# A change to a kernel

A Trainium2 kernel in raw Bass. Each change is traced through the code before it is run; then its result is given, and at the end why.

## The inputs

From the reference program:

~~~python
kernel_name = 'mk_adaln_ffn_d1_seqx_r8_3a8685'
~~~

The reference program's inputs, by name, type and shape:

~~~text
x: float32 [32, 32, 512]
itok_B_0_23: int32 [32]
L0_cond_W: float32 [512, 512]
L0_cond_b: float32 [512]
L0_cond_lora_As: float32 [32, 512, 16]
L0_cond_lora_Bs: float32 [32, 16, 512]
L0_ffn_router_w: float32 [512, 16]
L0_ffn_router_b: float32 [16]
L0_ffn_router_bias: float32 [16]
L0_ffn_ew1: float32 [16, 512, 128]
L0_ffn_eb1: float32 [16, 128]
L0_ffn_ew2: float32 [16, 512, 128]
L0_ffn_eb2: float32 [16, 128]
L0_ffn_ew3: float32 [16, 128, 512]
L0_ffn_eb3: float32 [16, 512]
L0_ffn_sw1: float32 [512, 256]
L0_ffn_sb1: float32 [256]
L0_ffn_sw2: float32 [512, 256]
L0_ffn_sb2: float32 [256]
L0_ffn_sw3: float32 [256, 512]
L0_ffn_sb3: float32 [512]
~~~

## The kernel

This version passes the check below. Parts that the changes do not touch are left out, as marked.

~~~python
from contextlib import ExitStack
import concourse.bass as bass
from concourse import mybir
F32 = mybir.dt.float32
F32R = mybir.dt.float32r
I32 = mybir.dt.int32
U32 = mybir.dt.uint32
BF16 = mybir.dt.bfloat16
ALU = mybir.AluOpType
ACT = mybir.ActivationFunctionType
AX = mybir.AxisListType
P = 128
SEQS, SEQ_LEN, DIM = 32, 32, 512
T = SEQS * SEQ_LEN
TILES = T // P
KC = DIM // P
SLOTS, RANK = 32, 16
LORA_SCALE = 32 / RANK
SEQ_PER_GROUP = P // RANK
COLS, QUARTER = 32, P // 32
GROUPS_L = SEQS * RANK // P
GT = T // GROUPS_L
E, INTER, SHARED = 16, 128, 256
GROUPS, PER_GROUP, LIM, K = 4, 4, 2, 2
PAIRS = 4
TOP = 8
BLOCKS = (K * T + E * (P - 1)) // P
FULL = K * T // P
BPAD = 32
W12 = KC * 2 * INTER
IC = SHARED // P
HALF = T // 2
XCHUNKS = GROUPS_L + 1
WARM_UP = 16
LOW_ON_PE = (5, 6, 7)
STACK = 96
BIG = 3.0e38
UNROLL = 4
AHEAD = UNROLL + 2
XT_RING = 4
EXPERTS_PER_LOAD = 4
ARENA_KIB = 180
LOOP_END = BLOCKS - BLOCKS % UNROLL
DRAINED = BLOCKS - LOOP_END
Y_RING = UNROLL
LOOP_AT, LEFT_AT, LOW_AT = range(BPAD, BPAD + 3)
STORED_AT, LOW_STORED_AT = BPAD + 4, BPAD + 4 + Y_RING
LOW_BLOCKS = (K * T - T) // P
UPPER_W12 = E // 2 * W12
assert E // 2 == TILES == 2 * GROUPS_L
assert K <= LIM and 2 * PAIRS == TILES and P == 1 << 7
assert LOOP_END == 28 and DRAINED == UNROLL - 1 == 3 and FULL % UNROLL == 0
def program(nc, x, xT, seq_slot, condWT, cond_b, lora, router_w, router_b, router_bias,
            w12, b12, w3, b3s, sw12, sb12, sw3, out):
    xt_rows = nc.dram_tensor("xt_rows", (T, DIM), F32, kind="Internal").ap()
    y_rows = nc.dram_tensor("y_rows", (K * T + BLOCKS * P, DIM), F32, kind="Internal").ap()
    with ExitStack() as ctx:
        def sb(name, shape, dt=F32):
            return ctx.enter_context(nc.sbuf_tensor(name, shape, dt))
        def sem(name):
            return ctx.enter_context(nc.semaphore(name))
        bank = [ctx.enter_context(nc.psum_tensor(f"bank{i}", [P, 512], F32)) for i in range(8)]
        rw_raw = sb("rw_raw", [P, KC, E])
        rw_split = sb("rw_split", [P, KC, 2, E], F32R)
        b3s_raw = sb("b3s_raw", [STACK, DIM])
        b3s_split = sb("b3s_split", [STACK, DIM], F32R)
        condb_sb = sb("condb_sb", [P, DIM])
        rbias_sb = sb("rbias_sb", [P, E])
        sb12_sb = sb("sb12_sb", [P, 2, IC])
        lh_at = -(-nc.sbuf_base // 32) * 32
        sb("lh_area", [P, 3 * GT])
        lhT_sb = nc.alloc_sbuf_tensor_at("lhT_sb", [P, GT], F32, offset=lh_at)
        lhT_split = (nc.alloc_sbuf_tensor_at("lhT_h", [P, GT], F32R, offset=lh_at + 4 * GT),
                     nc.alloc_sbuf_tensor_at("lhT_l", [P, GT], F32R, offset=lh_at + 8 * GT))
        gate = nc.alloc_sbuf_tensor_at("gate", [P, TILES, STACK], F32, offset=lh_at)
        arena_at = nc.sbuf_base
        sb("arena", [P, ARENA_KIB * 256])
        def at(kib, name, shape, dt=F32):
            return nc.alloc_sbuf_tensor_at(name, shape, dt, offset=arena_at + kib * 1024)
        xT_split = [(at(32 + 8 * g, f"xT_h{g}", [P, 2, KC, P], F32R), at(36 + 8 * g, f"xT_l{g}", [P, 2, KC, P], F32R))
                    for g in range(GROUPS_L)]
        w12_sb = at(0, "w12_sb", [P, E * W12])
        low_sb = at(0, "low_sb", [P, UPPER_W12 + TILES * DIM])
        high_sb = at(16, "high_sb", [P, TILES, DIM])
        diag = at(48, "diag", [P, len(LOW_ON_PE), P])
        condW_split = at(64, "condW_h", [P, KC, DIM], F32R), at(72, "condW_l", [P, KC, DIM], F32R)
        xT_raw = at(80, "xT_raw01", [P, 2, 2, KC, P])
        xT_raw2 = at(164, "xT_raw2", [P, 2, KC, P])
        condW_raw = at(88, "condW_raw", [P, KC, DIM])
        sw12_raw = at(88, "sw12_raw", [P, 2, KC, SHARED])
        w3_sb = at(64, "w3_sb", [P, E * DIM])
        xtT_split = [(at(96, "xtT_h0", [P, KC, HALF], F32R), at(104, "xtT_l0", [P, KC, HALF], F32R)),
                     (at(112, "xtT_h1", [P, KC, HALF], F32R), at(120, "xtT_l1", [P, KC, HALF], F32R))]
        b12_sb = at(96, "b12_sb", [P, E * 2 * INTER])
        x_sb = at(112, "x_sb", [P, TILES, DIM])
        sw12_split = at(128, "sw12_h", [P, 2, KC, SHARED], F32R), at(136, "sw12_l", [P, 2, KC, SHARED], F32R)
        xgT_sb = at(128, "xgT_sb", [P, 2, KC, P])
        y_ring = at(132, "y_ring01", [P, 2, DIM]), at(176, "y_ring23", [P, 2, DIM])
        pre_sb = at(136, "pre_sb", [P, 2, 2 * INTER])
        gl_sb = at(138, "gl_sb", [P, 2, INTER])
        h_sb = at(139, "h_sb", [P, 2, INTER])
        hT_sb = at(140, "hT_sb", [P, 2, P])
        sw3_raw = at(144, "sw3_raw", [P, IC, DIM])
# ... lines 104 to 115 left out
        sg_sb = at(176, "sg_sb", [P, 2, HALF])
        ident = sb("ident", [P, P])
        ones = sb("ones", [P, P])
        upper_b = sb("upper_b", [P, P], BF16)
# ... lines 120 to 141 left out
        pick = sb("pick", [P, TILES, K], U32)
        val = sb("val", [P, K, TILES])
        tmp = sb("tmp", [P, TILES, E])
        red = sb("red", [P, TILES])
        red2 = sb("red2", [P, TILES])
        sel = sb("sel", [P, K, TILES, E])
        chosen = sb("chosen", [P, TILES, E], BF16)
        gateT = sb("gateT", [STACK, T], F32R)
        padded_i = sb("padded_i", [P, E], I32)
        padded = sb("padded", [P, E], I32)
# ... lines 152 to 178 left out
        slot_no = sb("slot_no", [P, BPAD])
        seq_in, small_in, x_in, b12_in, sw3_in = (
            sem("seq_in"), sem("small_in"), sem("x_in"), sem("b12_in"), sem("sw3_in"))
        condW_in = [sem(f"condW_in{k}") for k in range(KC)]
        xT_in = [sem(f"xT_in{c}") for c in range(XCHUNKS)]
# ... lines 184 to 196 left out
        logits_done, shifted, exp_done, dve_step = sem("logits_done"), sem("shifted"), sem("exp_done"), sem("dve_step")
        chosen_ready, counts_done, ranks_done, onehots_ready, slots_done = (
            sem("chosen_ready"), sem("counts_done"), sem("ranks_done"), sem("onehots_ready"), sem("slots_done"))
        hs_hi, hs_done, sw3_hi, sw3_done = sem("hs_hi"), sem("hs_done"), sem("sw3_hi"), sem("sw3_done")
        b3s_in, b3s_hi, b3s_done, gate_ones = sem("b3s_in"), sem("b3s_hi"), sem("b3s_done"), sem("gate_ones")
        ahead_read, low_known, low_stored = sem("ahead_read"), sem("low_known"), sem("low_stored")
        left_ready, blk_hit_ready, blk_tok_ready, slot_row_ready = (
            sem("left_ready"), sem("blk_hit_ready"), sem("blk_tok_ready"), sem("slot_row_ready"))
        slot_tok_ready, eid_ready, gate_ready, gateT_done, gateT_copied = (
            sem("slot_tok_ready"), sem("eid_ready"), sem("gate_ready"), sem("gateT_done"), sem("gateT_copied"))
        sh_gate_done, sh_up_done, sh_silu, sh_hidden = (
            sem("sh_gate_done"), sem("sh_up_done"), sem("sh_silu"), sem("sh_hidden"))
        gathered = [sem(f"gathered{s}") for s in range(4)]
        xg_turned, xgT_copied, a_done, pre_ready, act_ready, h_ready = (
            sem("xg_turned"), sem("xgT_copied"), sem("a_done"), sem("pre_ready"), sem("act_ready"), sem("h_ready"))
        h_turned, hT_copied, y_done, y_copied = sem("h_turned"), sem("hT_copied"), sem("y_done"), sem("y_copied")
        y_scattered = [sem(f"y_scattered{s}") for s in range(Y_RING)]
        shared_done, acc_shared = sem("shared_done"), sem("acc_shared")
        diag_ready = sem("diag_ready")
        low_in = sem("low_in")
        high_in = [sem(f"high_in{n}") for n in range(TILES // 2)]
        acc_done, out_stored = sem("acc_done"), sem("out_stored")
        def xT_place(g):
            return xT_raw2 if g == 2 else xT_raw[:, g % 3]
        def xt_place(i):
            return xt_ring[i % XT_RING // 2][:, i % 2, :]
        def y_place(s):
            return y_ring[s % Y_RING // 2][:, s % 2, :]
        def stored(eng, at, least):
            return [eng.value_load(eid[0:1, at + s:at + s + 1], min_val=16 * least // Y_RING,
                                   max_val=16 * -(-BLOCKS // Y_RING)) for s in range(Y_RING)]
        def cond_bank(i):
            return bank[(0, 1, 7)[i % 3]]
        def hidden_bank(u, m):
            return bank[((7, 0), (2, 3), (1, 5), (7, 6))[u][m]]
        def shared_bank(i):
            return bank[(7, 0, 1, 2, 3, 4, 5, 6)[i]]
        def low_tiles(first, i, n=1):
            return low_sb[:, bass.ds(first + i * DIM, n * DIM)]
        def low_at(eng):
            return eng.value_load(eid[0:1, LOW_AT:LOW_AT + 1], min_val=0, max_val=UPPER_W12)
        def last_group(eng):
            return eng.value_load(eid[0:1, LOOP_AT:LOOP_AT + 1], min_val=FULL - UNROLL, max_val=LOOP_END - UNROLL)
        def blocks_left(eng):
            return eng.value_load(eid[0:1, LEFT_AT:LEFT_AT + 1], min_val=0, max_val=DRAINED)
        def each_group(eng, first, top, group):
            with eng.Fori(first, FULL, UNROLL) as b:
                group(b)
            with eng.If(top >= FULL):
                with eng.Fori(FULL, LOOP_END, UNROLL) as b:
                    with eng.If(b < top + UNROLL):
                        group(b)
        def drained(eng, left, drain):
            for n in range(1, DRAINED + 1):
                with eng.If(left == n):
                    drain(n)
        def load_experts(eng, first, last, w_sb, w):
            n, width = min(EXPERTS_PER_LOAD, last - first), w.shape[-1]
            for e in range(first, last, n):
                eng.dma_start(w_sb[:, e * width:(e + n) * width].rearrange("p (e c) -> p e c", e=n),
                              w[e:e + n].rearrange("e p c -> p e c")).then_inc(experts_in, 16)
        def xT_chunk(c):
            return (0, slice(c, c + 1)) if c < 2 else (c - 1, slice(0, 2))
        block = ctx.enter_context(nc.Block())
        @block.sync
        def _(sp):
            sp.dma_start(slot_i[:], seq_slot).then_inc(seq_in, 16)
            def load_xT(c):
                g, tiles = xT_chunk(c)
                if c == 4:
                    sp.wait_ge(xT_done, 2)
                    sp.wait_ge(lh_done, 1)
                sp.dma_start(xT_place(g)[:, tiles],
                             xT.rearrange("(g i) p k t -> g p i k t", i=2)[g][:, tiles]).then_inc(xT_in[c], 16)
# ... lines 271 to 297 left out
            for i in range(TILES):
                sp.wait_ge(y_copied, UNROLL + i)
                sp.dma_start(x_sb[:, i, :], x[i * P:(i + 1) * P, :]).then_inc(x_in, 16)
            by_tile = y_rows[0:K * T, :].rearrange("(k i p) d -> k p i d", k=K, p=P)
            sp.wait_ge(low_known, 1)
            first = low_at(sp)
            low_counts = stored(sp, LOW_STORED_AT, LOW_BLOCKS)
            counts = stored(sp, STORED_AT, FULL)
# ... lines 306 to 309 left out
            for n in range(TILES // 2):
                sp.dma_start(low_tiles(first, 2 * n, 2).rearrange("p (i d) -> p i d", i=2), by_tile[0][:, 2 * n:2 * n + 2]
                             ).then_inc(low_in, 16)
            for s in range(Y_RING):
                sp.wait_ge(y_scattered[s], counts[s])
# ... lines 315 to 318 left out
            for n in range(TILES):
                sp.wait_ge(acc_done, n + 1)
                sp.dma_start(out[n * P:(n + 1) * P, :], x_sb[:, n, :]).then_inc(out_stored, 16)
            sp.wait_ge(out_stored, 16 * TILES)
        @block.gpsimd
        def _(pool):
            pool.iota(part_i[:], pattern=[[0, 1]], base=0, channel_multiplier=1).then_inc(consts_ready, 1)
            pool.iota(cols_i[:], pattern=[[1, P]], base=0, channel_multiplier=0).then_inc(consts_ready, 1)
            pool.iota(slot_no_i[:], pattern=[[P, BPAD]], base=0, channel_multiplier=1).then_inc(consts_ready, 1)
            pool.memset(ident[:], 0.0).then_inc(pool_step, 1)
            pool.memset(lmask[:], LORA_SCALE).then_inc(pool_step, 1)
            pool.memset(ones[:], 1.0).then_inc(pool_step, 1)
            pool.memset(tri16[:], 1.0).then_inc(pool_step, 1)
            pool.memset(both[:], 0.0).then_inc(pool_step, 1)
            pool.wait_ge(pool_step, 5)
            pool.affine_select(out=ident[:], in_=ident[:], compare_op=ALU.not_equal, fill=1.0, base=0,
                               pattern=[[-1, P]], channel_multiplier=1).then_inc(consts_ready, 1)
            pool.affine_select(out=lmask[:], in_=lmask[:], compare_op=ALU.is_ge, fill=0.0, base=0,
# ... lines 337 to 342 left out
            pool.wait_ge(pool_step, 7)
            pool.tensor_tensor(lmask[:, 0:QUARTER], lmask[:, 0:QUARTER], lmask[:, QUARTER:], ALU.add).then_inc(consts_ready, 1)
            def gather_lora(g):
                if g >= 2:
                    pool.wait_ge(loraA_turned, g - 1)
                    pool.wait_ge(loraB_done, g - 1)
                pool.indirect_dma_start(lora_raw[:, g % 2, :], None, lora,
                                        bass.IndirectOffsetOnAxis(ap=lora_row[:, g:g + 1], axis=0)).then_inc(lora_in[g], 16)
# ... lines 351 to 376 left out
            def gather(b):
                if b >= 4:
                    pool.wait_ge(xg_turned, b - 3)
                pool.indirect_dma_start(xg_sb[:, b % 4, :], None, xt_rows,
                                        bass.IndirectOffsetOnAxis(ap=slot_tok[:, b:b + 1], axis=0)
                                        ).then_inc(gathered[b % 4], 16)
            def scatter(b):
                pool.wait_ge(y_copied, b + 1)
                pool.indirect_dma_start(y_rows, bass.IndirectOffsetOnAxis(ap=slot_row[:, b:b + 1], axis=0),
                                        y_place(b), None).then_inc(y_scattered[b % Y_RING], 16)
            def group(g):
                for b in range(g * UNROLL, (g + 1) * UNROLL):
                    if b + AHEAD < BPAD:
                        gather(b + AHEAD)
                    scatter(b)
            for b in range(AHEAD):
                gather(b)
            pool.wait_ge(slot_row_ready, 1)
            pool.wait_ge(eid_ready, 1)
            top = last_group(pool)
            for g in range(LOOP_END // UNROLL):
                if g * UNROLL < FULL:
                    group(g)
                else:
                    with pool.If(top >= g * UNROLL):
                        group(g)
            left = blocks_left(pool)
            for g in range(FULL // UNROLL, LOOP_END // UNROLL + 1):
                with pool.If(top == (g - 1) * UNROLL):
                    for n in range(DRAINED):
                        with pool.If(left > n):
                            scatter(g * UNROLL + n)
        @block.scalar
        def _(act):
            def hi_xT(c):
                g, tiles = xT_chunk(c)
                act.wait_ge(xT_in[c], 16)
                act.copy(xT_split[g][0][:, tiles], xT_place(g)[:, tiles]).then_inc(xT_hi, 1)
            def hi_condW(k):
                act.wait_ge(condW_in[k], 16)
                act.copy(condW_split[0][:, k, :], condW_raw[:, k, :]).then_inc(condW_hi, 1)
            def hi_lora(g):
                act.wait_ge(loraA_turned, g + 1)
                if g >= 2:
                    act.wait_ge(lh_done, g - 1)
                act.copy(loraA_sb[:, g % 2], bank[5][:].rearrange("p (k r) -> p k r", k=KC)).then_inc(loraA_copied, 1)
                if g >= 2:
                    act.wait_ge(cond_done, 2 * g - 2)
                act.copy(loraB_split[0][:, g % 2], lora_raw[:, g % 2, DIM:2 * DIM]).then_inc(loraB_hi, 1)
            def hi_lhT(g):
                act.wait_ge(lh_masked, g + 1)
                if g >= 1:
                    act.wait_ge(cond_done, 2 * g)
                act.copy(lhT_split[0][:, 0:P], lhT_sb[:, 0:P]).then_inc(lhT_hi, 1)
            def hi_xtT(i):
                act.wait_ge(xt_turned, i + 1)
                n, t = i * P // HALF, i * P % HALF
                act.copy(xtT_split[n][0][:, :, t:t + P],
                         bank[2 + i % 2][:].rearrange("p (k t) -> p k t", k=KC)).then_inc(xtT_hi, 1)
            def exps(q):
                tiles = slice(2 * q, 2 * q + 2)
                act.wait_ge(shifted, q + 1)
                act.activation(ex[:, tiles], lgs[:, tiles], ACT.Exp).then_inc(exp_done, 1)
            def copy_lgT(q):
                act.wait_ge(lgT_done, q + 1)
                act.activation(lgT[:], bank[6][0:2 * E, 0:2 * P], ACT.Identity, bias=rb_col[:, 0:1]).then_inc(lgT_copied, 1)
# ... lines 443 to 475 left out
            def gate_silu(u):
                act.wait_ge(sh_gate_done, u + 1)
                if u >= 2:
                    act.wait_ge(sh_hidden, u - 1)
                act.activation(sg_sb[:, u % 2, :], hidden_bank(u, 0)[:], ACT.Silu,
                               bias=sb12_sb[:, 0, u % IC:u % IC + 1]).then_inc(sh_silu, 1)
            def hi_hs(u):
                act.wait_ge(sh_hidden, u + 1)
                n, c = u // IC, u % IC
                act.copy(hsT_split[0][:, c, n * HALF:(n + 1) * HALF], hsT_sb[:, c, n * HALF:(n + 1) * HALF]).then_inc(hs_hi, 1)
# ... lines 486 to 495 left out
            act.wait_ge(b3s_in, 16)
            act.copy(b3s_split[:], b3s_raw[:]).then_inc(b3s_hi, 1)
            gate_silu(3)
            def copy_xgT(b, s):
                act.wait_ge(xg_turned, b + 1)
                act.copy(xgT_sb[:, s % 2], bank[s % 2][:].rearrange("p (k t) -> p k t", k=KC)).then_inc(xgT_copied, 1)
            def silu(b, s):
                act.wait_ge(pre_ready, b + 1)
                act.activation(gl_sb[:, s % 2, :], pre_sb[:, s % 2, 0:INTER], ACT.Silu).then_inc(act_ready, 1)
            def copy_hT(b, s):
                act.wait_ge(h_turned, b + 1)
                act.copy(hT_sb[:, s % 2, :], bank[4][:, 0:P]).then_inc(hT_copied, 1)
            def steps(b, s):
                copy_hT(b, s)
                copy_xgT(b + 2, s + 2)
                silu(b + 1, s + 1)
            act.wait_ge(sh_up_done, 2 * IC)
            copy_xgT(0, 0)
            copy_xgT(1, 1)
            for n in range(2):
                act.wait_ge(gateT_done, n + 1)
                act.copy(gateT[:, n * 512:(n + 1) * 512], bank[4 + n][0:STACK, :]).then_inc(gateT_copied, 1)
            silu(0, 0)
            hi_hs(3)
            act.wait_ge(eid_ready, 1)
            top = last_group(act)
            left = blocks_left(act)
            def group(b):
                for s in range(UNROLL):
                    steps(b + s, s)
            def drain(n):
                for s in range(n):
                    copy_hT(top + (UNROLL + s), s)
                    if s + 2 < n:
                        copy_xgT(top + (UNROLL + s + 2), s + 2)
                    if s + 1 < n:
                        silu(top + (UNROLL + s + 1), s + 1)
            each_group(act, 0, top, group)
            drained(act, left, drain)
            for n, i in enumerate(LOW_ON_PE):
                act.activation(diag[:, n, :], ident[:], ACT.Copy, scale=val[:, 0, i:i + 1]).then_inc(diag_ready, 1)
        @block.vector
        def _(dve):
            made = [0]
            def then(ins):
                made[0] += 1
                ins.then_inc(dve_step, 1)
                dve.wait_ge(dve_step, made[0])
            def over_tiles(ap, n=TILES):
                return ap.unsqueeze(1).to_broadcast([P, n, E])
            def over_experts(ap, n=TILES):
                return ap.unsqueeze(2).to_broadcast([P, n, E])
            dve.wait_ge(consts_ready, 3)
            then(dve.tensor_scalar(part16_i[:], part_i[:], RANK - 1, None, ALU.bitwise_and))
            then(dve.tensor_copy(part16[:], part16_i[:]))
            dve.wait_ge(seq_in, 16)
            then(dve.tensor_copy(slot_f[:], slot_i[:]))
            then(dve.tensor_scalar(slot_f2[:], slot_f[:], float(RANK), None, ALU.mult))
            dve.tensor_scalar(lora_row[:], slot_f2[:], part16[:, 0:1], None, ALU.add).then_inc(lora_row_ready, 1)
            then(dve.tensor_copy(cols[:], cols_i[:, 0:BPAD]))
            then(dve.tensor_copy(slot_no[:], slot_no_i[:]))
            then(dve.tensor_scalar(pair_row[:], slot_no[:, 0:K * TILES], float(-K * T), None, ALU.add))
            def rest(lo, whole, hi, made_sem):
                dve.tensor_tensor(lo, whole, hi.bitcast(F32), ALU.subtract).then_inc(made_sem, 1)
            def lo_condW(k):
                dve.wait_ge(condW_hi, k + 1)
                rest(condW_split[1][:, k, :], condW_raw[:, k, :], condW_split[0][:, k, :], condW_done)
            def lo_xT(c):
                g, tiles = xT_chunk(c)
                hi, lo = xT_split[g]
                dve.wait_ge(xT_hi, c + 1)
                rest(lo[:, tiles], xT_place(g)[:, tiles], hi[:, tiles], xT_done)
            def lo_lora(g):
                dve.wait_ge(loraB_hi, g + 1)
                rest(loraB_split[1][:, g % 2], lora_raw[:, g % 2, DIM:2 * DIM], loraB_split[0][:, g % 2], loraB_done)
            def mask_lh(g):
                dve.wait_ge(lh_done, g + 1)
                halves = "p (h t) -> p h t"
                dve.tensor_tensor(lhT_sb[:, 0:P].rearrange(halves, h=2),
                                  bank[4][:, 0:P // 2].unsqueeze(1).to_broadcast([P, 2, P // 2]),
                                  lmask[:, 0:QUARTER].rearrange("p q r -> p (q r)").rearrange(halves, h=2), ALU.mult
                                  ).then_inc(lh_masked, 1)
                dve.wait_ge(lhT_hi, g + 1)
                rest(lhT_split[1][:, 0:P], lhT_sb[:, 0:P], lhT_split[0][:, 0:P], lhT_done)
            def lo_xtT(i):
                dve.wait_ge(xtT_hi, i + 1)
                n, t = i * P // HALF, i * P % HALF
                rest(xtT_split[n][1][:, :, t:t + P], bank[2 + i % 2][:].rearrange("p (k t) -> p k t", k=KC),
                     xtT_split[n][0][:, :, t:t + P], xtT_done)
            lg = bank[6][:, 2 * P:3 * P].rearrange("p (i e) -> p i e", e=E)
            def shift_logits(q):
                tiles = slice(2 * q, 2 * q + 2)
                dve.wait_ge(logits_done, q + 1)
                then(dve.tensor_reduce(red[:, tiles], lg[:, tiles], AX.X, ALU.max))
                dve.tensor_tensor(lgs[:, tiles], lg[:, tiles], over_experts(red[:, tiles], 2), ALU.subtract).then_inc(shifted, 1)
            def choose(q):
                tiles = slice(2 * q, 2 * q + 2)
                dve.wait_ge(exp_done, q + 1)
                then(dve.tensor_reduce(red[:, tiles], ex[:, tiles], AX.X, ALU.add))
                then(dve.reciprocal(red2[:, tiles], red[:, tiles]))
                then(dve.tensor_tensor(tmp[:, tiles], ex[:, tiles], over_experts(red2[:, tiles], 2), ALU.mult))
                then(dve.tensor_tensor(sc[:, tiles], tmp[:, tiles], over_tiles(rbias_sb[:], 2), ALU.add))
                for i in range(2 * q, 2 * q + 2):
                    made[0] += 1
# ... lines 600 to 604 left out
                dve.wait_ge(dve_step, made[0])
                for k, order in enumerate((ALU.min, ALU.max)):
                    then(dve.tensor_tensor(pick[:, tiles, k], best_at[:, tiles, 0], best_at[:, tiles, 1], order))
                by_pick = [P, K, 2, E]
                then(dve.tensor_tensor(sel[:, :, tiles], pick[:, tiles].rearrange("p i k -> p k i").unsqueeze(3).to_broadcast(by_pick),
                                       cols_i[:, 0:E].unsqueeze(1).unsqueeze(1).to_broadcast(by_pick), ALU.is_equal))
                dve.tensor_tensor(chosen[:, tiles], sel[:, 0, tiles], sel[:, 1, tiles], ALU.add).then_inc(chosen_ready, 1)
            lo_condW(0)
            lo_xT(0)
# ... lines 614 to 624 left out
            for i in range(TILES):
                dve.wait_ge(cond_done, i + 1)
                if i >= XT_RING:
                    dve.wait_ge(xt_stored[i % XT_RING], 16 * (i // XT_RING))
                dve.tensor_tensor(xt_place(i), cond_bank(i)[:], condb_sb[:], ALU.add).then_inc(xt_ready, 1)
                if i in (3, 5, 7):
                    shift_logits((i - 3) // 2)
# ... lines 632 to 644 left out
            def hidden(u):
                dve.wait_ge(sh_up_done, u + 1)
                dve.wait_ge(sh_silu, u + 1)
                n, c = u // IC, u % IC
                dve.scalar_tensor_tensor(out=hsT_sb[:, c, n * HALF:(n + 1) * HALF], in0=hidden_bank(u, 1)[:],
                                         scalar=sb12_sb[:, 1, c:c + 1], in1=sg_sb[:, u % 2, :],
                                         op0=ALU.add, op1=ALU.mult).then_inc(sh_hidden, 1)
            dve.wait_ge(consts_ready, 8)
            choose(PAIRS - 2)
# ... lines 654 to 669 left out
            NJ = K * TILES
# ... lines 671 to 678 left out
            then(dve.tensor_reduce(val[:], sel_sc, AX.X, ALU.add))
            then(dve.tensor_tensor(sc[:], sel_sc[:, 0], sel_sc[:, 1], ALU.add))
            hidden(1)
            dve.wait_ge(slots_done, 1)
# ... lines 683 to 688 left out
            hidden(2)
            then(dve.tensor_tensor(ends[:], base[:], padded[:], ALU.add))
            then(dve.tensor_tensor(ecmp, ends[0:1, :].unsqueeze(1).to_broadcast([1, BPAD, E]),
                                   slot_no[0:1, 0:BPAD].unsqueeze(2).to_broadcast([1, BPAD, E]), ALU.is_le))
            then(dve.tensor_reduce(eid_f[:], ecmp, AX.X, ALU.add))
            then(dve.tensor_scalar(nused[:], ends[0:1, E - 1:E], 1.0 / P, None, ALU.mult))
            dve.tensor_scalar(eid[0:1, LEFT_AT:LEFT_AT + 1], nused[:], DRAINED, None, ALU.bitwise_and).then_inc(left_ready, 1)
# ... lines 696 to 700 left out
            dve.engine_nop().then_inc(eid_ready, 1)
            then(dve.tensor_scalar(slot_f32, slot_pair[:], float(K * T), None, ALU.add))
            then(dve.tensor_scalar(slot_empty, slot_pair[:], 0.0, None, ALU.is_equal))
            then(dve.tensor_tensor(slot_empty, slot_empty, slot_no[:], ALU.mult))
            then(dve.tensor_tensor(slot_row[:], slot_f32, slot_empty, ALU.add))
            dve.engine_nop().then_inc(slot_row_ready, 1)
            then(dve.tensor_scalar(slots_back[:], cols[0:1, 0:Y_RING], -1.0, float(Y_RING - 1), ALU.mult, ALU.add))
            then(dve.tensor_scalar(nused_f[:], ends[0:1, E - 1:E], 1.0 / P, None, ALU.mult))
            then(dve.tensor_scalar(low_base[:], padded[0:1, :], 0, None, ALU.is_gt))
# ... lines 710 to 713 left out
            then(dve.tensor_scalar(low_f[:], low_slots[:], 1.0 / P, None, ALU.mult))
            then(dve.tensor_scalar(stored_i[:, 0], slots_back[:], nused_f[:, 0:1], None, ALU.add))
            then(dve.tensor_scalar(stored_i[:, 1], slots_back[:], low_f[:, 0:1], None, ALU.add))
            dve.tensor_scalar(eid[0:1, STORED_AT:STORED_AT + 2 * Y_RING], stored_i[:].rearrange("p a s -> p (a s)"),
                              2, 4, ALU.arith_shift_right, ALU.logical_shift_left).then_inc(low_known, 1)
            hidden(3)
            dve.wait_ge(b12_in, 16)
            def add_bias(b, s):
                e = dve.value_load(eid[0:1, bass.ds(b, 1)], min_val=0, max_val=E - 1)
                dve.wait_ge(a_done, b + 1)
                dve.tensor_tensor(pre_sb[:, s % 2, :], bank[2 + s % 2][:, 0:2 * INTER],
                                  b12_sb[:, bass.ds(e * (2 * INTER), 2 * INTER)], ALU.add).then_inc(pre_ready, 1)
            def times_up(b, s):
                dve.wait_ge(act_ready, b + 1)
                dve.tensor_tensor(h_sb[:, s % 2, :], gl_sb[:, s % 2, :], pre_sb[:, s % 2, INTER:], ALU.mult).then_inc(h_ready, 1)
            def copy_y(b, s):
                dve.wait_ge(y_done, b + 1)
                if not (isinstance(b, int) and b < Y_RING):
                    dve.wait_ge(y_scattered[s % Y_RING], (b - s % Y_RING) * (16 // Y_RING))
                dve.tensor_copy(y_place(s), bank[5 + s % 2][:]).then_inc(y_copied, 1)
            add_bias(0, 0)
            times_up(0, 0)
            def rest_hs(u):
                dve.wait_ge(hs_hi, u + 1)
                n, c = u // IC, u % IC
                unit = (slice(None), c, slice(n * HALF, (n + 1) * HALF))
                rest(hsT_split[1][unit], hsT_sb[unit], hsT_split[0][unit], hs_done)
            def rest_sw3(c):
                dve.wait_ge(sw3_hi, 1)
                rest(sw3_split[1][:, c, :], sw3_raw[:, c, :], sw3_split[0][:, c, :], sw3_done)
            def rest_b3s():
                dve.wait_ge(b3s_hi, 1)
                dve.tensor_tensor(b3s_split[32:64, :], b3s_raw[32:64, :], b3s_split[32:64, :].bitcast(F32), ALU.subtract
                                  ).then_inc(b3s_done, 1)
            for b in range(2 * UNROLL):
# ... lines 749 to 761 left out
                    left = blocks_left(dve)
                if b == 6:
                    first = low_at(dve)
            def group(b):
                for s in range(UNROLL):
                    add_bias(b + (s + 1), s + 1)
                    times_up(b + (s + 1), s + 1)
                    copy_y(b + s, s)
            def drain(n):
                for s in range(n):
                    if s + 1 < n:
                        add_bias(top + (UNROLL + s + 1), s + 1)
                        times_up(top + (UNROLL + s + 1), s + 1)
                    copy_y(top + (UNROLL + s), s)
            each_group(dve, 2 * UNROLL, top, group)
            drained(dve, left, drain)
            dve.wait_ge(x_in, 16 * TILES)
            def add_shared(i, last=False):
                dve.wait_ge(shared_done, i + 1)
                ins = dve.tensor_tensor(x_sb[:, i, :], x_sb[:, i, :], shared_bank(i)[:], ALU.add)
                if last:
                    ins.then_inc(acc_done, 1)
                else:
                    ins.then_inc(acc_shared, 1)
                    dve.wait_ge(acc_shared, i + 1)
            def add_low(i):
                then(dve.scalar_tensor_tensor(out=x_sb[:, i, :], in0=low_tiles(first, i), scalar=val[:, 0, i:i + 1],
                                              in1=x_sb[:, i, :], op0=ALU.mult, op1=ALU.add))
            def add_high(i, last=True):
                dve.wait_ge(high_in[i // 2], 16)
                ins = dve.scalar_tensor_tensor(out=x_sb[:, i, :], in0=high_sb[:, i, :], scalar=val[:, 1, i:i + 1],
                                               in1=x_sb[:, i, :], op0=ALU.mult, op1=ALU.add)
                if last:
                    ins.then_inc(acc_done, 1)
                else:
                    then(ins)
            dve.wait_ge(low_in, 16 * TILES // 2)
            add_low(0)
            add_shared(0)
            add_low(1)
            add_low(2)
            add_shared(1)
            add_low(3)
            add_shared(2)
            add_low(4)
            add_shared(3)
            add_high(0)
            add_high(1)
            add_shared(4)
            add_high(2)
            add_high(3)
            add_shared(5)
            add_high(4)
            add_high(5)
            add_high(6, last=False)
            add_shared(6, last=True)
            add_high(7, last=False)
            add_shared(7, last=True)
        @block.tensor
        def _(pe):
            def product(out, a, b, start, stop):
                for n, (p, q) in enumerate(((0, 0), (0, 1), (1, 0))):
                    mm = pe.matmul(out, a[p], b[q], start=(start and n == 0), stop=(stop and n == 2))
                return mm
            def xT_tile(k, i):
                return [part[:, i % 2, k, :] for part in xT_split[i // 2]]
            def cond_w(i, first, last):
                if first == 0:
                    pe.wait_ge(xT_done, i + 1 if i < 2 else i // 2 + 2)
                    if i >= 3:
                        pe.wait_ge(xt_ready, i - 2)
                for k in range(first, last):
                    if i == 0:
                        pe.wait_ge(condW_done, k + 1)
                    product(cond_bank(i)[:], xT_tile(k, i), [part[:, k, :] for part in condW_split],
                            start=(k == 0), stop=False)
            def turn_lora(g):
                pe.wait_ge(lora_in[g], 16)
                for k in range(KC):
                    mm = pe.transpose(bank[5][:, k * P:(k + 1) * P], lora_raw[:, g % 2, k * P:(k + 1) * P], ident[:])
                mm.then_inc(loraA_turned, 1)
            def lora_h(g):
                pe.wait_ge(loraA_copied, g + 1)
                if g == 0:
                    pe.wait_ge(xT_in[0], 16)
                pe.wait_ge(xT_in[g + 1], 16)
                for k in range(KC):
                    for c in range(QUARTER):
                        cols, t = slice(c * COLS, (c + 1) * COLS), c % 2 * P // 2
                        mm = pe.matmul(bank[4][cols, 0:P // 2], loraA_sb[:, g % 2, k, cols],
                                       xT_place(g)[:, c // 2, k, t:t + P // 2], start=(k == 0), stop=(k == KC - 1))
                mm.then_inc(lh_done, 1)
            def cond_lora(g):
                pe.wait_ge(lhT_done, g + 1)
                pe.wait_ge(loraB_done, g + 1)
                for n, (p, q) in enumerate(((0, 0), (0, 1), (1, 0))):
                    for i in range(2 * g, 2 * g + 2):
                        rows = slice(i % 2 * P // 2, (i % 2 + 1) * P // 2)
                        mm = pe.matmul(cond_bank(i)[:], lhT_split[p][rows, 0:P], loraB_split[q][rows, g % 2, :],
                                       start=False, stop=(n == 2))
                        if n == 2:
                            mm.then_inc(cond_done, 1)
            def turn_xt(i):
                pe.wait_ge(xt_ready, i + 1)
                if i >= 2:
                    pe.wait_ge(xtT_done, i - 1)
                for k in range(KC):
                    mm = pe.transpose(bank[2 + i % 2][:, k * P:(k + 1) * P], xt_place(i)[:, k * P:(k + 1) * P], ident[:])
                mm.then_inc(xt_turned, 1)
            def logits_turned(q):
                pe.wait_ge(xtT_done, 2 * q + 2)
                if q >= 1:
                    pe.wait_ge(shifted, q)
                n, t = 2 * q * P // HALF, 2 * q * P % HALF
                for k in range(KC):
                    for part in range(2):
                        mm = pe.matmul(bank[6][0:2 * E, 0:2 * P], rw_split[:, k].rearrange("p m e -> p (m e)"),
                                       xtT_split[n][part][:, k, t:t + 2 * P],
                                       start=(k == 0 and part == 0), stop=(k == KC - 1 and part == 1))
                mm.then_inc(lgT_done, 1)
            def logits(q):
                if q == 0:
                    pe.wait_ge(pool_step, 9)
                pe.wait_ge(lgT_copied, q + 1)
                for i in range(2 * q, 2 * q + 2):
                    mm = pe.matmul(bank[6][:, 2 * P + i * E:2 * P + (i + 1) * E], lgT[:, (i % 2) * P:(i % 2 + 1) * P],
                                   both[0:2 * E, :], start=True, stop=True)
                mm.then_inc(logits_done, 1)
            def shared_up(u, parts=(0, 1), first=0, last=KC):
                n, c = u // IC, u % IC
                if u == 3 and first == 0 and parts[0] == 0:
                    pe.wait_ge(sh_hidden, 1)
                for m in parts:
                    if u == 3 and m == 1:
                        pe.wait_ge(slot_tok_ready, 1)
                    for k in range(first, last):
                        mm = product(hidden_bank(u, m)[:], [part[:, m, k, c * P:(c + 1) * P] for part in sw12_split],
                                     [part[:, k, :] for part in xtT_split[n]], start=(k == 0), stop=(k == KC - 1))
                    if last == KC:
                        mm.then_inc((sh_gate_done, sh_up_done)[m], 1)
            pe.wait_ge(consts_ready, 4)
            for _ in range(WARM_UP):
                pe.transpose(bank[7][:, 0:P], ident[:], ident[:])
            cond_w(0, 0, KC)
            cond_w(1, 0, KC)
# ... lines 907 to 945 left out
            mm.then_inc(counts_done, 1)
            pe.matmul(bank[4][:, 0:P], upper_b[:], chosen[:].rearrange("p i e -> p (i e)"), start=True, stop=False)
            for i in range(TILES - 1):
                n = TILES - 1 - i
                mm = pe.matmul(bank[4][:, (i + 1) * E:P], ones_b[:], chosen[:, i, :].unsqueeze(1).to_broadcast([P, n, E]),
                               start=False, stop=(i == TILES - 2))
            mm.then_inc(ranks_done, 1)
            shared_up(1, (1,))
# ... lines 954 to 965 left out
            def turn_xg(b, s):
                pe.wait_ge(gathered[s % 4], ((b - s % 4) + 4) * 4)
                for k in range(KC):
                    mm = pe.transpose(bank[s % 2][:, k * P:(k + 1) * P], xg_sb[:, s % 4, k * P:(k + 1) * P], ident[:])
                mm.then_inc(xg_turned, 1)
            def expert_of(b):
                return pe.value_load(eid[0:1, bass.ds(b, 1)], min_val=0, max_val=E - 1)
            def up(b, s, e, first, last):
                if first == 0:
                    pe.wait_ge(xgT_copied, b + 1)
                for k in range(first, last):
                    mm = pe.matmul(bank[2 + s % 2][:, 0:2 * INTER], xgT_sb[:, s % 2, k, :],
                                   w12_sb[:, bass.ds(e * W12 + k * 2 * INTER, 2 * INTER)],
                                   start=(k == 0), stop=(k == KC - 1))
                if last == KC:
                    mm.then_inc(a_done, 1)
            def turn_h(b, s):
                if isinstance(b, int) and b == 0:
                    pe.wait_ge(gateT_copied, 2)
                    pe.wait_ge(sh_hidden, 4)
                pe.wait_ge(h_ready, b + 1)
                pe.transpose(bank[4][:, 0:P], h_sb[:, s % 2, :], ident[:]).then_inc(h_turned, 1)
            def down(b, s):
                e = expert_of(b)
                pe.wait_ge(hT_copied, b + 1)
                if not (isinstance(b, int) and b < 2):
                    pe.wait_ge(y_copied, b - 1)
                pe.matmul(bank[5 + s % 2][:], hT_sb[:, s % 2, :], w3_sb[:, bass.ds(e * DIM, DIM)],
                          start=True, stop=True).then_inc(y_done, 1)
            def steps(b, s):
                e = expert_of(b + 1)
                up(b + 1, s + 1, e, 0, KC // 2)
                turn_h(b, s)
                turn_xg(b + 2, s + 2)
                up(b + 1, s + 1, e, KC // 2, KC)
                down(b, s)
            turn_xg(0, 0)
            shared_up(3, (1,), KC - 1, KC)
            pe.wait_ge(gate_ready, 1)
            pe.wait_ge(sh_hidden, 3)
            for i in range(TILES):
                mm = pe.transpose(bank[4 + i // 4][0:STACK, (i % 4) * P:(i % 4 + 1) * P], gate[:, i, :], ident[:])
                if i % 4 == 3:
                    mm.then_inc(gateT_done, 1)
            turn_xg(1, 1)
            pe.wait_ge(eid_ready, 1)
            pe.wait_ge(experts_in, 16 * ((E + E // 2) // EXPERTS_PER_LOAD + E // 2 // 2))
            e0 = expert_of(0)
            up(0, 0, e0, 0, KC)
            for b in range(UNROLL):
                steps(b, b)
                if b == 0:
                    top = last_group(pe)
                if b == 1:
                    left = blocks_left(pe)
                if b == 2:
                    pe.wait_ge(low_known, 1)
                    first = low_at(pe)
            def group(b):
                for s in range(UNROLL):
                    steps(b + s, s)
            def drain(n):
                for s in range(n):
                    b = top + (UNROLL + s)
                    if s + 1 < n:
                        e = expert_of(b + 1)
                        up(b + 1, s + 1, e, 0, KC // 2)
                    turn_h(b, s)
                    if s + 2 < n:
                        turn_xg(b + 2, s + 2)
                    if s + 1 < n:
                        up(b + 1, s + 1, e, KC // 2, KC)
                    down(b, s)
            each_group(pe, UNROLL, top, group)
            drained(pe, left, drain)
            pe.wait_ge(xgT_copied, top + (UNROLL + 2))
            pe.sem_inc(ahead_read, 1)
            pe.wait_ge(pre_ready, top + (UNROLL + 1))
            pe.sem_inc(ahead_read, 1)
            pe.wait_ge(ahead_read, 2)
            pe.wait_ge(sw3_done, IC)
            pe.wait_ge(hs_done, 2 * IC)
            pe.wait_ge(b3s_done, 1)
            for i in range(TILES):
                if shared_bank(i) in (bank[5], bank[6]):
                    pe.wait_ge(acc_shared, 1)
                for c in range(IC):
                    product(shared_bank(i)[:], [part[:, c, i * P:(i + 1) * P] for part in hsT_split],
                            [part[:, c, :] for part in sw3_split], start=(c == 0), stop=False)
                mm = pe.matmul(shared_bank(i)[:], gateT[:, i * P:(i + 1) * P], b3s_split[:], start=False,
                               stop=(i not in LOW_ON_PE))
                if i in LOW_ON_PE:
                    n = LOW_ON_PE.index(i)
                    pe.wait_ge(diag_ready, n + 1)
                    pe.wait_ge(low_in, 16 * TILES // 2)
                    mm = pe.matmul(shared_bank(i)[:], diag[:, n, :], low_tiles(first, i), start=False, stop=True)
                mm.then_inc(shared_done, 1)
def kernel(x, itok_B_0_23, L0_cond_W, L0_cond_b, L0_cond_lora_As, L0_cond_lora_Bs, L0_ffn_router_w,
           L0_ffn_router_b, L0_ffn_router_bias, L0_ffn_ew1, L0_ffn_eb1, L0_ffn_ew2, L0_ffn_eb2, L0_ffn_ew3,
           L0_ffn_eb3, L0_ffn_sw1, L0_ffn_sb1, L0_ffn_sw2, L0_ffn_sb2, L0_ffn_sw3, L0_ffn_sb3):
    import numpy as np
    import concourse.bacc as bacc
    from concourse.bass_utils import run_bass_kernel_spmd
    def chunks(w):
        w = np.asarray(w)
        return w.reshape(-1, P, w.shape[-1]).transpose(1, 0, 2)
    xf = np.asarray(x).reshape(T, DIM)
    w12 = np.concatenate([np.asarray(L0_ffn_ew1), np.asarray(L0_ffn_ew2)], axis=-1)
    w12 = w12.reshape(E, KC, P, 2 * INTER).transpose(0, 2, 1, 3).reshape(E, P, W12)
    b3s = np.concatenate([np.asarray(L0_ffn_eb3), np.asarray(L0_ffn_sb3)[None]], axis=0)
    b3s = np.tile(np.pad(b3s, ((0, 32 - E - 1), (0, 0))), (3, 1))
    laid = {
        "x": xf,
        "xT": xf.reshape(TILES, P, KC, P).transpose(0, 3, 2, 1),
        "seq_slot": np.repeat(np.asarray(itok_B_0_23), RANK).reshape(GROUPS_L, P).T,
        "condWT": np.asarray(L0_cond_W).T.reshape(KC, P, DIM),
        "cond_b": np.asarray(L0_cond_b),
        "lora": np.concatenate([np.asarray(L0_cond_lora_As).transpose(0, 2, 1),
                                np.asarray(L0_cond_lora_Bs)], axis=-1).reshape(SLOTS * RANK, 2 * DIM),
        "router_w": chunks(L0_ffn_router_w),
        "router_b": np.concatenate([np.asarray(L0_ffn_router_b), np.zeros(E, np.float32)])[:, None],
        "router_bias": np.asarray(L0_ffn_router_bias),
        "w12": w12,
        "b12": np.concatenate([np.asarray(L0_ffn_eb1), np.asarray(L0_ffn_eb2)], axis=-1).reshape(-1),
        "w3": np.asarray(L0_ffn_ew3),
        "b3s": b3s,
        "sw12": np.stack([chunks(L0_ffn_sw1), chunks(L0_ffn_sw2)], axis=1),
        "sb12": np.stack([np.asarray(L0_ffn_sb1).reshape(IC, P).T, np.asarray(L0_ffn_sb2).reshape(IC, P).T], axis=1),
        "sw3": chunks(L0_ffn_sw3),
    }
    nc = bacc.Bacc("TRN2", target_bir_lowering=False, num_devices=1)
    arrays, args = {}, []
    for name, a in laid.items():
        a = np.ascontiguousarray(a)
        arrays[f"in_{name}"] = a
        args.append(nc.dram_tensor(f"in_{name}", a.shape, mybir.dt.from_np(a.dtype), kind="ExternalInput").ap())
    args.append(nc.dram_tensor("out_0", (T, DIM), F32, kind="ExternalOutput").ap())
    program(nc, *args)
    r = run_bass_kernel_spmd(nc, [arrays], core_ids=[0])
    return r.results[0]["out_0"].reshape(SEQS, SEQ_LEN, DIM)
~~~

## The check

Each version is built for the chip and then run in the instruction-level simulator with its race detector on. The run must end, and the outputs must be finite and agree with the reference within bounds. A version can fail by a data race, a semaphore race, a deadlock, NaN or inf, wrong values, a read of memory that it has not written, or a refusal by the build. The simulator fills memory that was never written with NaN and refuses most reads of bytes that still belong to an earlier tile.

## Change 1, to the kernel above

~~~diff
--- before.py
+++ after.py
@@ -32,7 +32,7 @@
 HALF = T // 2
 XCHUNKS = GROUPS_L + 1
 WARM_UP = 16
-LOW_ON_PE = (5, 6, 7)
+LOW_ON_POOL = (3, 4, 5, 6, 7)
 STACK = 96
 BIG = 3.0e38
 UNROLL = 4
@@ -82,7 +82,6 @@
         w12_sb = at(0, "w12_sb", [P, E * W12])
         low_sb = at(0, "low_sb", [P, UPPER_W12 + TILES * DIM])
         high_sb = at(16, "high_sb", [P, TILES, DIM])
-        diag = at(48, "diag", [P, len(LOW_ON_PE), P])
         condW_split = at(64, "condW_h", [P, KC, DIM], F32R), at(72, "condW_l", [P, KC, DIM], F32R)
         xT_raw = at(80, "xT_raw01", [P, 2, 2, KC, P])
         xT_raw2 = at(164, "xT_raw2", [P, 2, KC, P])
@@ -212,7 +211,7 @@
         h_turned, hT_copied, y_done, y_copied = sem("h_turned"), sem("hT_copied"), sem("y_done"), sem("y_copied")
         y_scattered = [sem(f"y_scattered{s}") for s in range(Y_RING)]
         shared_done, acc_shared = sem("shared_done"), sem("acc_shared")
-        diag_ready = sem("diag_ready")
+        low_scaled, low_added = sem("low_scaled"), sem("low_added")
         low_in = sem("low_in")
         high_in = [sem(f"high_in{n}") for n in range(TILES // 2)]
         acc_done, out_stored = sem("acc_done"), sem("out_stored")
@@ -394,6 +393,8 @@
             pool.wait_ge(slot_row_ready, 1)
             pool.wait_ge(eid_ready, 1)
             top = last_group(pool)
+            pool.wait_ge(low_known, 1)
+            first = low_at(pool)
             for g in range(LOOP_END // UNROLL):
                 if g * UNROLL < FULL:
                     group(g)
@@ -406,6 +407,10 @@
                     for n in range(DRAINED):
                         with pool.If(left > n):
                             scatter(g * UNROLL + n)
+            pool.wait_ge(x_in, 16 * TILES)
+            for n, i in enumerate(LOW_ON_POOL):
+                pool.wait_ge(low_scaled, n + 1)
+                pool.tensor_tensor(x_sb[:, i, :], x_sb[:, i, :], low_tiles(first, i), ALU.add).then_inc(low_added, 1)
         @block.scalar
         def _(act):
             def hi_xT(c):
@@ -520,6 +525,8 @@
             act.wait_ge(eid_ready, 1)
             top = last_group(act)
             left = blocks_left(act)
+            act.wait_ge(low_known, 1)
+            first = low_at(act)
             def group(b):
                 for s in range(UNROLL):
                     steps(b + s, s)
@@ -532,8 +539,9 @@
                         silu(top + (UNROLL + s + 1), s + 1)
             each_group(act, 0, top, group)
             drained(act, left, drain)
-            for n, i in enumerate(LOW_ON_PE):
-                act.activation(diag[:, n, :], ident[:], ACT.Copy, scale=val[:, 0, i:i + 1]).then_inc(diag_ready, 1)
+            act.wait_ge(low_in, 16 * TILES // 2)
+            for i in LOW_ON_POOL:
+                act.activation(low_tiles(first, i), low_tiles(first, i), ACT.Copy, scale=val[:, 0, i:i + 1]).then_inc(low_scaled, 1)
         @block.vector
         def _(dve):
             made = [0]
@@ -777,6 +785,8 @@
             drained(dve, left, drain)
             dve.wait_ge(x_in, 16 * TILES)
             def add_shared(i, last=False):
+                if i in LOW_ON_POOL:
+                    dve.wait_ge(low_added, LOW_ON_POOL.index(i) + 1)
                 dve.wait_ge(shared_done, i + 1)
                 ins = dve.tensor_tensor(x_sb[:, i, :], x_sb[:, i, :], shared_bank(i)[:], ALU.add)
                 if last:
@@ -789,6 +799,8 @@
                                               in1=x_sb[:, i, :], op0=ALU.mult, op1=ALU.add))
             def add_high(i, last=True):
                 dve.wait_ge(high_in[i // 2], 16)
+                if not last:
+                    dve.wait_ge(low_added, LOW_ON_POOL.index(i) + 1)
                 ins = dve.scalar_tensor_tensor(out=x_sb[:, i, :], in0=high_sb[:, i, :], scalar=val[:, 1, i:i + 1],
                                                in1=x_sb[:, i, :], op0=ALU.mult, op1=ALU.add)
                 if last:
@@ -796,25 +808,20 @@
                 else:
                     then(ins)
             dve.wait_ge(low_in, 16 * TILES // 2)
-            add_low(0)
-            add_shared(0)
-            add_low(1)
-            add_low(2)
-            add_shared(1)
-            add_low(3)
-            add_shared(2)
-            add_low(4)
+            for i in range(3):
+                add_low(i)
+                add_shared(i)
             add_shared(3)
+            add_shared(4)
             add_high(0)
             add_high(1)
-            add_shared(4)
+            add_shared(5)
             add_high(2)
             add_high(3)
-            add_shared(5)
+            add_shared(6)
             add_high(4)
             add_high(5)
-            add_high(6, last=False)
-            add_shared(6, last=True)
+            add_high(6)
             add_high(7, last=False)
             add_shared(7, last=True)
         @block.tensor
@@ -1018,9 +1025,6 @@
                     top = last_group(pe)
                 if b == 1:
                     left = blocks_left(pe)
-                if b == 2:
-                    pe.wait_ge(low_known, 1)
-                    first = low_at(pe)
             def group(b):
                 for s in range(UNROLL):
                     steps(b + s, s)
@@ -1052,14 +1056,8 @@
                 for c in range(IC):
                     product(shared_bank(i)[:], [part[:, c, i * P:(i + 1) * P] for part in hsT_split],
                             [part[:, c, :] for part in sw3_split], start=(c == 0), stop=False)
-                mm = pe.matmul(shared_bank(i)[:], gateT[:, i * P:(i + 1) * P], b3s_split[:], start=False,
-                               stop=(i not in LOW_ON_PE))
-                if i in LOW_ON_PE:
-                    n = LOW_ON_PE.index(i)
-                    pe.wait_ge(diag_ready, n + 1)
-                    pe.wait_ge(low_in, 16 * TILES // 2)
-                    mm = pe.matmul(shared_bank(i)[:], diag[:, n, :], low_tiles(first, i), start=False, stop=True)
-                mm.then_inc(shared_done, 1)
+                pe.matmul(shared_bank(i)[:], gateT[:, i * P:(i + 1) * P], b3s_split[:], start=False, stop=True
+                          ).then_inc(shared_done, 1)
 def kernel(x, itok_B_0_23, L0_cond_W, L0_cond_b, L0_cond_lora_As, L0_cond_lora_Bs, L0_ffn_router_w,
            L0_ffn_router_b, L0_ffn_router_bias, L0_ffn_ew1, L0_ffn_eb1, L0_ffn_ew2, L0_ffn_eb2, L0_ffn_ew3,
            L0_ffn_eb3, L0_ffn_sw1, L0_ffn_sb1, L0_ffn_sw2, L0_ffn_sb2, L0_ffn_sw3, L0_ffn_sb3):
~~~

### Trace

1. The diff in order.
- `LOW_ON_PE = (5, 6, 7)` becomes `LOW_ON_POOL = (3, 4, 5, 6, 7)`.
- The `diag` buffer (arena 48 KiB) and semaphore `diag_ready` go; `low_scaled` and `low_added` come.
- gpsimd: `low_known` wait and `first = low_at(pool)` before the groups; after the scatters, waits on `x_in` and `low_scaled`, then adds into `x_sb[:, i, :]`.
- scalar: `low_known` wait and `first`; at the end a `low_in` wait and in-place scaling of `low_tiles(first, i)`.
- vector: `low_added` waits in `add_shared` and `add_high`; a new tail order.
- tensor: `low_known` wait, `first`, the `diag` matmul and its two waits go; the bias matmul takes `stop=True` and increments `shared_done`.

2. Can Pool's early `low_known` wait close a cycle? The increment sits on the DVE write to `eid[0:1, STORED_AT:...]`, after `slot_row_ready` and before `hidden(3)` in DVE order. Pool reaches the new wait after `gather(0)` to `gather(5)`, `slot_row_ready` and `eid_ready`. The printed DVE lines between `slot_row_ready` and `low_known` are `then` steps on its own results; lines 710 to 713 are left out. `hidden(2)` comes before `eid_ready`, which Pool already awaited. Pool's early gathers need `xg_turned` 1 and 2, unchanged. No printed line before `low_known` needs a scatter, so Pool is released.

3. ACT's `low_known` wait follows `silu(0, 0)`, which waits on `pre_ready` 1. `add_bias(0, 0)` makes that after `hidden(3)`, itself after `low_known`. The wait is already met on arrival.

4. Is `eid[LOW_AT]` written when Pool and ACT load it? Its writer lies in left-out lines. SP printed `sp.wait_ge(low_known, 1)` followed by `low_at(sp)`, the same gate and load, and DVE's last printed `eid` write carries `low_known`. The printed lines show no later write of that cell.

5. Bounds of the dynamic slice: `W12` = 4·2·128 = 1024, `UPPER_W12` = 8192, and `low_sb` holds 8192 + 8·512 = 12288 elements. With `first` at most 8192 and `i` = 7, the end is 8192 + 3584 + 512 = 12288, exactly inside.

6. ACT's in-place scaling. First trip `i=3`: wait `low_in` ≥ 16·8//2 = 64. SP issues four low loads of 16 each, so 64 means all four landed, and no partial count can satisfy it. ACT writes tiles 3 to 7 only. DVE's `add_low` runs for `range(3)`, so it reads tiles 0 to 2. PE no longer reads low tiles. Could the write strike `w12` bytes still read by PE? The DMA wrote those same bytes before `low_in`; ACT is ordered after it, and the guard before that DMA is in left-out lines that the diff does not touch. Against `high_sb` (16 to 32 KiB): the footprint is the same one the low DMAs and the earlier PE and DVE reads had. For `first` = 0 it is 0 to 16 KiB, for 8192 it is 32 to 48 KiB; both miss `high_sb`. An intermediate value cannot be excluded from printed lines, but it would already make the two loads overlap.

7. Operand legality: ACT reads and writes fp32 SBUF with scale `val[:, 0, i:i+1]`, a `[P, 1]` pointer as used for `diag`. `val` comes from a DVE `then` before `eid_ready`, which ACT waits on. Pool's `tensor_tensor` has three fp32 SBUF operands; the Trainium skill bars GpSimd from PSUM, and none is there.

8. Pool's adds. `pool.wait_ge(x_in, 16 * TILES)` is 128, the sum of all eight loads, each of which awaited `y_copied` 4 to 11; at least 16 blocks are copied. With `n=0`, `i=3`, it waits `low_scaled` 1, reads tile 3, writes `x_sb` tile 3 and sets `low_added` 1. The middle trip is `n=2`, `i=5`, value 3; the last is `n=4`, `i=7`, value 5. Does `low_added` = n+1 name tile n? The Trainium skill says an instruction completes when all eight cores are done and that each core finishes its share of N before N+1, so completions keep order. It also warns that consecutive Pool instructions do not synchronise cores; these touch different tiles, so no stale read arises. ACT is strict FIFO by the same skill, covering `low_scaled`.

9. DVE against Pool on `x_sb`. DVE does `add_low(0)`, `add_shared(0)`, and so on through tile 2, which Pool never touches. `add_shared(3)` waits `low_added` 1, `add_shared(4)` 2, `add_shared(5)` 3, `add_shared(6)` 4. `add_high(3)` to `add_high(6)` have `last=True` and no wait of their own: does one precede Pool's add? Each follows `add_shared` of its own tile in the tail. Tile 7 starts with `add_high(7, last=False)`, which waits for 5. Closed for every tile.

10. Same-engine dependencies. `add_low` uses `then`. `add_shared(0..6)` increments `acc_shared` and waits i+1, in the order 0 to 6, so values 1 to 7 match. `add_high(7)` goes through `then` before `add_shared(7, last=True)`. Each tile's read-after-write has a semaphore.

11. `acc_done` order: `add_high` 0, 1, 2, 3, 4, 5, 6, then `add_shared(7)`. SP's `acc_done` n+1 matches tile n; eight increments in all. Tiles 0 to 6 each have low, shared and high before the store; tile 7 likewise. No term is dropped or doubled.

12. Removed PE waits. `diag_ready` and `low_in` stood before the last matmul of tiles 5, 6 and 7, on banks 4, 5 and 6. Did they protect a bank? Bank 4's last ACT reader is `copy_hT`, awaited as `hT_copied` in `down`. Banks 5 and 6 wait `acc_shared` 1, set by DVE after its last `copy_y`. They also came after the group's first matmul, so they never guarded its opening write. The PE `low_known` wait only served the removed load. The bias matmul now ends the group with `stop=True`, and `shared_done` reaches 8.

13. End cycle: DVE awaits Pool, Pool awaits ACT, ACT awaits SP's low loads. SP's printed low-store counts depend on scatters Pool issued before its new waits. PE's `acc_shared` 1 needs only tile 0, which has no Pool wait. No loop is visible.

14. No fault was found. The riskiest new access is Pool's write of `x_sb` beside DVE's; `dve.wait_ge(low_added, LOW_ON_POOL.index(i) + 1)` closes it. The residue is the left-out low-load guard and builder behaviour for the dynamic ACT output. The version is expected to pass.

Verdict before the run: it passes the check (chance of passing: 88 in 100).

### Result

The version passed the check. It also gave the right result on a Trainium2 chip.

## Why change 1 passed

A near version failed with a data race:

~~~text
RaceCondition: Single-core race (core 0)
READ(x_sb_76) without proper synchronization with prior op WRITE(x_sb_76) which is Pool instruction #75, but this READ is only synchronized with Pool instructions through #74.
Prior Instruction I-804 :  PL TensorTensor out=[dt.float32@x_sb_76_set+3584:[[4096, 128], [1, 512]]] in=[dt.float32@x_sb_76_set+3584:[[4096, 128], [1, 512]], dt.float32@low_sb_62_set:R[Pool_tmp_809][[12288, 128], [1, 512]]] op=AluOpType.add  update:S[low_added]++1
[cut]
~~~

From that version to this one:

~~~diff
--- before.py
+++ after.py
@@ -800,4 +800,6 @@
             def add_high(i, last=True):
                 dve.wait_ge(high_in[i // 2], 16)
+                if not last:
+                    dve.wait_ge(low_added, LOW_ON_POOL.index(i) + 1)
                 ins = dve.scalar_tensor_tensor(out=x_sb[:, i, :], in0=high_sb[:, i, :], scalar=val[:, 1, i:i + 1],
                                                in1=x_sb[:, i, :], op0=ALU.mult, op1=ALU.add)
~~~

Tile 7 is the weak point. It is the only tile whose high term precedes its shared term: `add_high(7, last=False)`, then `add_shared(7, last=True)`. For tiles 3 to 6 the `low_added` wait in `add_shared` comes before `add_high` in DVE order. For tile 7 it comes after, so `add_high(7)` needs its own.

The added line under `if not last:` supplies it: `LOW_ON_POOL.index(7) + 1` is 5, the count after Pool's fifth add.

The near version lacked that line. Its message names Pool's write at offset 3584 = 7·512, which is tile 7, by I-804, the add that increments `low_added`, and a READ synchronized only through Pool #74, one short of #75. The message as printed does not name the reader, but the two lines that end the race act only on DVE's `add_high(7)`, whose one other wait, on `high_in`, does not cover Pool's add.

Rule: another engine's read-modify-write of the same bytes needs a semaphore wait that covers the write. The Trainium skill says engines are independent and that unsynced concurrent access is a real hazard; the message enforces it. In the kernel before the change no printed Pool line wrote `x_sb`, and DVE's own steps plus `x_in` covered those lines.

The trace in hindsight. The forecast was right. Step 9 decided it: it sought an `add_high` preceding Pool's add and closed tile 7 with the wait for 5. One phrase there is false: `add_high(3)` to `add_high(6)` have "no wait of their own"; each waits `high_in[i // 2]` ≥ 16, and only the `low_added` wait is absent. Step 13's "before its new waits" holds only for the waits on `x_in` and `low_scaled`; Pool's new `low_known` wait precedes every scatter, and step 2 had cleared that one. The other recounted numbers hold: 12288, 64, 128, and `acc_shared` 1 to 7. Steps 2, 4 and 6 rested partly on left-out lines: DVE before `low_known`, the `eid[LOW_AT]` writer, and the guard on the low loads. The pass settles these and the dynamic ACT output for the inputs run; the right chip result agrees. Step 14's riskiest access, Pool writing `x_sb` beside DVE, is the near version's fault.

To carry over. When part of an accumulation moves to another engine, find for each tile the first later access on the engine that adds its other terms and check that it waits for the new engine's count, especially for a tile whose terms are added in a different order.
